# A change to a kernel

A Trainium2 kernel in raw Bass for eight cores. Each change is traced through the code before it is run; then its result is given, and at the end why.

## The inputs

The reference program's inputs, by name, type and shape, before any split over the cores:

~~~text
L0_attn_x: float32 [4, 2048, 2048]
L0_attn_Wq: float32 [2048, 1024]
L0_attn_Wk: float32 [2048, 1024]
L0_attn_Wkg1: float32 [2048, 16]
L0_attn_Wkg2: float32 [16, 1024]
L0_attn_bkg2: float32 [1024]
L0_attn_Wv: float32 [2048, 2048]
L0_attn_Wg: float32 [2048, 2048]
L0_attn_bg: float32 [2048]
L0_attn_Wo: float32 [2048, 2048]
L0_ffn_w_gate: float32 [8192, 2048]
L0_ffn_w_up: float32 [8192, 2048]
L0_ffn_w_down: float32 [2048, 8192]
~~~

## The kernel

This version passes the check below. Parts that the changes do not touch are left out, as marked.

~~~python
import contextlib
import numpy as np
import concourse.bass as bass
import concourse.mybir as mybir
from concourse.bass_utils import run_bass_kernel_spmd
F32 = mybir.dt.float32
BF16 = mybir.dt.bfloat16
FP16 = mybir.dt.float16
FP8 = mybir.dt.float8e4
I8T = mybir.dt.int8
AF = mybir.ActivationFunctionType
OP = mybir.AluOpType
AX = mybir.AxisListType
D = 2048
# ... lines 15 to 17 left out
TOK = 1024
NCH = TOK // CH
GA = 512
CPG = GA // CH
NG = TOK // GA
I8 = 8192
EPS = 1e-5
# ... lines 25 to 38 left out
NS = 32
RING = 6
SUMS_ATT = "av" * 5 + "vav" * 6 + "a" * (6 + 8 + 40 + 6)
class Own:
    def __init__(self, h, sem):
        self.h, self.sem, self.n, self.last, self.met = h, sem, {}, None, {}
    def __call__(self, instr, sem=None):
        sem = self.sem if sem is None else sem
        self.n[sem.name] = self.n.get(sem.name, 0) + 1
        self.last = (sem, self.n[sem.name])
        instr.then_inc(sem, 1)
        return self.last
    def wait(self):
        if self.last:
            self.h.wait_ge(*self.last)
    def need(self, tok):
        if tok and self.met.get(tok[0].name, 0) < tok[1]:
            self.met[tok[0].name] = tok[1]
            self.h.wait_ge(*tok)
def gate_up_order():
    alone, both = list(range(NS)), list(range(NS, 64))
    steps = [("g", oc, (0,)) for oc in alone] + [("g", oc, (0, 1)) for oc in both]
    for a, b in zip(alone, both):
        steps += [("u", b, (0, 1)), ("u", a, (0,))]
    steps.append(("g", 0, (1,)))
    for oc in alone[1:]:
        steps += [("g", oc, (1,)), ("u", oc - 1, (1,))]
# ... lines 66 to 72 stand in the diff
        table.append([(k + i, g) for i, g in enumerate(grps)])
        k += len(grps)
    return table, k
UNITS, NUNIT = unit_table()
LAST_UNIT = [max(k for us in UNITS for k, g in us if g == gg) for gg in range(2)]
FIRST_UP = min(s for s in range(NGU) if STEPS_GU[s][0] == "u")
FIRST_1 = min(s for s in range(NGU) if 1 in STEPS_GU[s][2])
FIRST_C = max(s for s in range(NGU) if 0 in STEPS_GU[s][2]) + 1
# ... lines 81 to 87 stand in the diff
        self.n, self.what, self.entry, self.pos = n, what, entry, pos
        self.eng, self.count, self.slot, self.prev = eng, count, slot, prev
        self.nth = prev.nth + 1 if prev else 1
        self.col = 64 * (what[0] == "u") + what[1]
def entry_table():
    ents, at_step, jobs, first = [], [], [], {}
# ... lines 94 to 100 stand in the diff
        turn[0] += 1
        jobs.append(Job(len(jobs), what, entry, entry.i if entry else len(ents) - 1, eng, count[eng],
                        slot, last.get(slot)))
        last[slot] = jobs[-1]
    def add_sum(eng, slots):
        what = next(sums)
        sums_left[what[0]] -= 1
        add_job(what, None, eng, slots)
    def add(what, step, slots):
        e = Entry(len(ents), what, step)
        ents.append(e)
        if what in first:
            e.of = first[what]
            e.of.stored = True
        else:
            first[what] = e
            add_job(what, e, "t", slots)
            e.job = jobs[-1]
        return e
    for eng in SUMS_ATT:
# ... lines 121 to 133 stand in the diff
            elif sums_left["d"] and not sums_left["u"] and dma + JOB <= pe:
# ... lines 135 to 159 stand in the diff
            ns[e.slot] += 1
            e.nstore = ns[e.slot]
        if e.of is not None:
            nl[e.slot] += 1
            e.nload = nl[e.slot]
    return ents, at_step, jobs
ENTS, ENT_AT, JOBS = entry_table()
SUMS, FJOBS = JOBS[:len(SUMS_ATT)], JOBS[len(SUMS_ATT):]
def sums_done(kind, eng):
# ... lines 169 to 178 stand in the diff
    assert min(s for s in range(NSTEP) for j in jobs_of_step(s)
               if j.what[0] == "gud"[m] and j.entry) > STEP_SUM[m] + 1
class Transform:
    def __init__(self, n, nq, rot, t_had, vfree, afree, base, prep=None):
        self.n, self.nq = n, nq
        self.t_stats, self.t_xh, self.t_tr = prep or ([], [], [])
        self.had = [t_had + q for q in range(nq)]
# ... lines 186 to 190 left out
        def rec(lo, m):
# ... lines 192 to 196 left out
            for i in range(m // 2):
                a, b = lo + i, lo + m // 2 + i
                sa, sb = idx[a], idx[b]
                self.pairs.append((sa, sb, spare, lo + m - 1, m == nq))
                idx[a], spare = spare, sa
        rec(0, nq)
        self.idx, self.spare = idx, spare
        self.finals = [x for p in self.pairs if p[4] for x in (p[2], p[1])]
        self.free = [spare, self.M] + self.A
        self.b_hb, self.b_fw, self.b_ab, self.b_mx, self.b_bc, self.b_q = base
        np_, na = len(self.pairs), nq
        self.t_pair, self.t_abs, self.t_max = [None] * np_, [None] * na, [None] * na
        t, ip, ia, im = t_had, 0, 0, 1
        while im < na:
            vb, ab = vfree(t), afree(t)
            while ip < np_ and vb > 0 and self.had[self.pairs[ip][3]] < t:
                self.t_pair[ip] = t
                ip, vb = ip + 1, vb - 2.6
            while im < na and vb > 0 and self.t_abs[im] is not None and self.t_abs[im] < t:
                self.t_max[im] = t
                im, vb = im + 1, vb - 1.3
            while ia < na and ab > 0:
                p = np_ - na // 2 + ia // 2
                if self.t_pair[p] is None or self.t_pair[p] >= t:
                    break
                if ia >= 2 and self.t_max[max(1, ia - 2)] is None:
                    break
                self.t_abs[ia] = t
                ia, ab = ia + 1, ab - 2.0
# ... lines 226 to 231 left out
        vb, ab = vfree(t), afree(t)
        while len(self.t_qc) < nq:
            while len(self.t_q) < nq and vb > 0 and (len(self.t_q) < 4 or
                                                     len(self.t_qc) > len(self.t_q) - 4):
                self.t_q.append(t)
                vb -= 2.4
            while len(self.t_qc) < len(self.t_q) and ab > 0 and self.t_q[len(self.t_qc)] <= t:
                self.t_qc.append(t)
                ab -= 2.0
            t += 1
            vb, ab = vfree(t), afree(t)
        self.t_end = t
XF = [
    Transform(0, 4, 4, -13, lambda t: 9.0, lambda t: 9.0, (8, 0, 0, 0, 0, 0),
              ([-22 + 2 * c for c in range(4)], [-21 + 2 * c for c in range(4)],
# ... lines 247 to 255 stand in the diff
assert DOWN_FIRST or XF[2].t_bc + 2 < STEP_SUM[2] and STEP_SUM[2] + 2 < NGU
def wo_order(G, u):
    if G:
# ... lines 259 to 277 left out
def build():
# ... lines 279 to 296 left out
    y_out = nc.dram_tensor("y", [TOK, D], F32, kind="ExternalOutput").ap()
    tern_gu = nc.dram_tensor("tern_gu", [2 * NS * 128, D], FP8, kind="Internal").ap()
    tern_d = nc.dram_tensor("tern_d", [64 * 128, D], FP8, kind="Internal").ap()
    x1_d = nc.dram_tensor("x1_d", [TOK, D], BF16, kind="Internal").ap()
    top = contextlib.ExitStack()
    RA = lambda name, shape, dt: top.enter_context(nc.sbuf_tensor(name, shape, dt))
    SEM = lambda name: top.enter_context(nc.semaphore(name))
# ... lines 304 to 314 left out
    bst = RA("bst", [128, CPG, 24], F32)
    mv = RA("mv", [128, CPG, 2], F32)
    rstd = RA("rstd", [128, CPG], F32)
    bstw = RA("bstw", [128, CPG, 24], F32)
    mvw = RA("mvw", [128, CPG, 2], F32)
    rstdw = RA("rstdw", [128, CPG], F32)
# ... lines 321 to 324 left out
    deq8 = [RA(f"deq8_{g}", [128, CPG], F32) for g in range(2)]
# ... lines 326 to 332 left out
    KB = 1024
    O_X, O_R, O_P0, O_K, O_Q0, O_Q1 = 0, 32 * KB, 64 * KB, 96 * KB, 128 * KB, 144 * KB
    O_W, O_M = 160 * KB, 184 * KB
# ... lines 336 to 341 left out
    wfb = [AT(f"wfb{i}", [128, D], F32, off) for i, off in enumerate(
        [O_W + 8 * KB * i for i in range(3)] + [O_X + 8 * KB * i for i in range(4)] + [O_M + 8 * KB])]
    tq = [AT(f"tq{i}", [128, 16, 128], FP8, O_M + 2 * KB * ((i - 2) % RING + (4 if i < 2 else 0)))
# ... lines 345 to 386 left out
    a_t = [AT(f"a_t{c}", [128, D], FP16, O_M + 4 * KB * c) for c in range(CPG)]
    ps = [top.enter_context(nc.psum_tensor(f"ps{i}", [128, 512], F32)) for i in range(8)]
# ... lines 389 to 394 left out
        [quad(P2[g], q) for q in range(16)] + [quad(xq[g], q).bitcast(FP16) for q in range(4)]
        for g in range(2)]
    XQ_DST = [[quad(xq[g], q) for q in range(4)] for g in range(2)] + [
# ... lines 398 to 405 stand in the diff
    s_wkf, s_wk = [SEM(f"wk_loaded{i}") for i in range(3)], [SEM(f"wk_cast{i}") for i in range(2)]
    s_lv, s_lr, s_lx = SEM("ln_var"), SEM("ln_rstd"), SEM("ln_done")
    s_xtp, s_xte = SEM("x_transposed"), SEM("x_transposed_copied")
# ... lines 409 to 425 left out
    s_wo = [SEM(f"wo_loaded{b}") for b in range(4)]
    s_wm, s_we = SEM("wo_mm"), SEM("wo_evacuated")
    s_xl = [SEM(f"x_res_loaded{g}") for g in range(2)]
# ... lines 429 to 435 stand in the diff
    s_tl = [SEM(f"tern_loaded{i}") for i in range(RING)]
    s_gu, s_gue, s_sig, s_sg = SEM("gu_mm"), SEM("gu_evacuated"), SEM("g_sigmoid"), SEM("g_silu")
    s_dn, s_dnb, s_dev = SEM("dn_tile_used"), SEM("dn_bank_done"), SEM("dn_evacuated")
    s_pv, s_pr, s_xh = SEM("prep_var"), SEM("prep_rstd"), SEM("xhat_ready")
    s_hb, s_hbe = SEM("had_bank_done"), SEM("had_bank_evacuated")
    s_fw, s_ab, s_mx = SEM("butterfly_final"), SEM("abs_done"), SEM("max_taken")
    s_mr, s_mtp = SEM("max_ready"), SEM("max_transposed")
# ... lines 443 to 455 stand in the diff
            return
        prev = ENTS[e.i - RING]
        if prev.step is not None:
            h.wait_ge(*used(prev.step))
        if prev.stored:
            h.wait_ge(s_st[prev.slot], 16 * prev.nstore)
    def job_loaded(h, j):
        h.wait_ge(s_wfl[j.slot], 16 * j.nth)
    def wait_job(h, j):
        h.wait_ge({"a": s_wab, "v": s_wav, "t": s_ter}[j.eng], j.count)
    def copy_of(what):
        kind, i = what
        if kind == "d":
            return tern_d[i * 128:(i + 1) * 128, :]
        r = 2 * i + "gu".index(kind)
        return tern_gu[r * 128:(r + 1) * 128, :]
# ... lines 472 to 487 left out
    def tensor_program(t):
# ... lines 489 to 642 left out
        def gates(e, n):
            r, h, oc, half = RU[("g", e, n)], 2 * e + n // 4, n // 2 % 2, n % 2
# ... lines 645 to 723 left out
        def wo_part(G, u, js):
            cb, ci = wo_order(G, u)
# ... lines 726 to 731 left out
        def wo_unit(G, u):
            if G == 0 and u in (4, 8, 9):
                t.wait_ge(s_wo[wo_order(G, u)[0]], 16)
            t.wait_ge(s_we, 16 * G + u - 3)
# ... lines 736 to 771 left out
        def hadamard_quad(x, q):
            src = SLOTS[x.n][q]
            if q == 0:
                if x.n < 2:
                    t.wait_ge(s_hbe, x.b_hb)
                else:
                    t.wait_ge(s_gue, LAST_UNIT[x.n - 2] + 1)
# ... lines 779 to 803 left out
        def beside(step):
            for x in XF:
                for c, at in enumerate(x.t_tr):
                    if at == step:
# ... lines 808 to 816 left out
        def wait_tile(e):
            if e.job is not None:
                t.wait_ge(s_ter, e.job.count)
            else:
                t.wait_ge(s_tl[e.slot], 16 * e.nload)
        def gate_up(step):
# ... lines 823 to 870 stand in the diff
            v.memset(tile[:], 1.0)
        for i, val in enumerate(CVALS):
            ms = v.memset(cst_t[:, i:i + 1], val)
        ms.then_inc(s_set, 1)
        def x_stats(n):
            v.wait_ge(s_xin[n % 2], 16 * (n // 2 + 1))
            if n >= 1:
                own.wait()
            for i in range(4):
                own(v.bn_stats(out=bst[:, 0, 6 * i:6 * i + 6],
                               in_=xin[n % 2][:, i * 512:(i + 1) * 512]))
            own.wait()
            if n >= 2:
                v.wait_ge(s_lx, n - 1)
            own(v.bn_aggr(out=mvx[:, n % 2, :], in_=bst[:, 0, :]), s_lv)
        def x_norm(n):
# ... lines 887 to 889 left out
            v.tensor_scalar(out=xhat_dst(n), in0=xin[n % 2][:], scalar1=mvx[:, n % 2, 0:1],
                            scalar2=rstdx[:, n % 2:n % 2 + 1], op0=OP.subtract,
                            op1=OP.mult).then_inc(s_lx, 1)
# ... lines 893 to 897 left out
        def k_decay(n, half):
# ... lines 899 to 901 left out
            v.tensor_tensor(out=kp[:, c, half * 512:(half + 1) * 512], in0=ps[half][:, 0:512],
                            in1=dec_of(n, half)[:], op=OP.mult).then_inc(s_kpe[half], 1)
# ... lines 904 to 913 left out
        v.tensor_tensor(out=wkg2_t[64:65, :], in0=bk_tmp[64:65, :], in1=wkg2_t[64:65, :],
                        op=OP.subtract).then_inc(s_set, 1)
# ... lines 916 to 946 left out
        own.wait()
        own(v.memset(rmask[:, :, 0:1], 0.0))
        own.wait()
        def decay_scan(h):
# ... lines 951 to 953 left out
            v.tensor_tensor_scan(out=gkc[:].rearrange("p c f -> p (c f)"),
                                 data0=rmask[:].rearrange("p c f -> p (c f)"), data1=gkln[:],
                                 initial=0.0, op0=OP.mult, op1=OP.add).then_inc(s_sc, 1)
        decay_scan(0)
        for h in range(H):
# ... lines 959 to 961 left out
            for half in range(2):
                m = 2 * h + half
                v.wait_ge(s_qm, m + 1)
                v.tensor_tensor(out=kq[:, h, 4 * half:4 * half + 4, 1, :],
# ... lines 966 to 968 left out
                                op=OP.mult).then_inc(s_qe, 1)
            v.wait_ge(s_ke, 2 * h + 2)
            v.tensor_tensor(out=kq[:, h, :, 0, :], in0=kq[:, h, :, 0, :],
                            in1=e3[:].rearrange("p (c f) -> p c f", c=NCH),
                            op=OP.mult).then_inc(s_ked, 1)
# ... lines 974 to 983 left out
        def gates(e, n):
            r, h, oc, half = RU[("g", e, n)], 2 * e + n // 4, n // 2 % 2, n % 2
            dst = P_T[half][:, pj(half, 2 * h + oc), :]
            v.wait_ge(s_sig2, 8 * e + n + 1)
            v.scalar_tensor_tensor(out=dst, in0=ps[r % 3][:, 0:512],
                                   scalar=bg_c[:, 2 * h + oc:2 * h + oc + 1], in1=dst, op0=OP.add,
                                   op1=OP.mult).then_inc(s_re, 1)
        def block(e, r):
# ... lines 992 to 996 left out
            v.tensor_tensor(out=amT[:, n % 2].rearrange("p c h f -> p (c h) f"),
                            in0=ps[3][:, 0:512].rearrange("p (c f) -> p c f", c=4),
                            in1=mask_t[:, None, :].to_broadcast([128, 4, CH]),
                            op=OP.mult).then_inc(s_amk, 1)
# ... lines 1001 to 1030 left out
        def o_aggr(e):
            own.wait()
# ... lines 1033 to 1085 left out
        def wo_stats(G, u):
            cb, ci = wo_order(G, u)
            v.wait_ge(s_we, 16 * G + u + 1)
            a = a_t[ci % 2 if G else ci]
            own(v.bn_stats(out=bstw[:, ci, 6 * cb:6 * cb + 6], in_=a[:, cb * 512:(cb + 1) * 512]))
            if cb == 3:
                own.wait()
                own(v.bn_aggr(out=mvw[:, ci, :], in_=bstw[:, ci, :]), s_av)
        def x1_sum(G, ci):
            a = a_t[ci % 2 if G else ci]
            v.wait_ge(s_ar, 4 * G + ci + 1)
            tok = own(v.tensor_scalar(out=a[:], in0=a[:], scalar1=mvw[:, ci, 0:1],
# ... lines 1098 to 1109 left out
        def weight_scales(n):
# ... lines 1111 to 1114 left out
            own.wait()
# ... lines 1116 to 1122 left out
        def clamp(e):
            v.wait_ge(s_wsc, e.job.count)
# ... lines 1125 to 1127 left out
            v.tensor_scalar(out=tq[e.slot][:].rearrange("p j c -> p (j c)"),
                            in0=wfb[e.job.slot][:].bitcast(I8T)[:, 0:D], scalar1=1.0, scalar2=-1.0,
                            op0=OP.min, op1=OP.max, saturate=False).then_inc(s_ter, 1)
# ... lines 1131 to 1133 left out
        def aggregate(c, sem=None):
            own.wait()
            own(v.bn_aggr(out=mv[:, c, :], in_=bst[:, c, :]), sem)
        def xhat(x, c):
            v.wait_ge(s_pr, x.n * CPG + c + 1)
            if x.n == 1 and c == 0:
                v.wait_ge(s_xq, 4)
            v.tensor_scalar(out=xh[c], in0=x_res[:, x.n * CPG + c, :], scalar1=mv[:, c, 0:1],
                            scalar2=rstd[:, c:c + 1], op0=OP.subtract,
                            op1=OP.mult).then_inc(s_xh, 1)
# ... lines 1144 to 1161 left out
        def fold(x):
            m = SLOTS[x.n][x.M]
            own.wait()
            own(v.tensor_tensor(out=m[:, 0:1024], in0=m[:, 0:1024], in1=m[:, 1024:2048], op=OP.max))
            own.wait()
            own(v.tensor_tensor(out=m[:, 0:512], in0=m[:, 0:512], in1=m[:, 512:1024], op=OP.max),
                s_mr)
        def diag(x, i, col):
            d = SLOTS[x.n][x.M if i else x.spare].bitcast(F32)[:, 512:1024]
            own.wait()
# ... lines 1172 to 1175 left out
        def columns(x):
# ... lines 1177 to 1180 left out
            own.wait()
            if x.n < 2:
                own(v.tensor_scalar(out=am1[g][:], in0=amx[:], scalar1=CW2 / HS, scalar2=EPS,
                                    op0=OP.mult, op1=OP.max))
                own.wait()
                own(v.reciprocal(out=kcol[:], in_=am1[g][:]))
                own.wait()
# ... lines 1188 to 1193 left out
            else:
                own(v.tensor_tensor(out=amx[:], in0=amx[:], in1=am1[g][:], op=OP.mult))
                own.wait()
                own(v.tensor_scalar(out=gcol[:], in0=amx[:], scalar1=CW8 / HS, scalar2=EPS,
                                    op0=OP.mult, op1=OP.max))
                own.wait()
                own(v.reciprocal(out=kcol[:], in_=gcol[:]))
                own.wait()
                own(v.tensor_tensor(out=kcol[:], in0=kcol[:], in1=am1[g][:], op=OP.mult))
                own.wait()
# ... lines 1204 to 1206 left out
                own(v.tensor_scalar(out=deq8[g][:], in0=gcol[:], scalar1=s127[:, 2:3], scalar2=None,
                                    op0=OP.mult, op1=OP.bypass))
        def bcast_copy(x, i):
            v.wait_ge(s_bc, x.b_bc + i + 1)
            dst = bc_g[x.n][:] if i else SLOTS[x.n][x.spare].bitcast(F32)[:, 0:512]
            tok = own(v.tensor_copy(out=dst, in_=bank7[:, 0:512]), s_bcc)
            if i == 0:
                scaled[x.n] = tok
        def quantise(x, i):
            own.need(scaled[x.n])
            if i >= 4:
                v.wait_ge(s_xq, x.b_q + i - 3)
            S = SLOTS[x.n]
            k = S[x.spare].bitcast(F32)[:, 0:512]
            v.tensor_tensor(out=int8_tile(x, i).rearrange("p (j f) -> p j f", j=4),
# ... lines 1222 to 1246 stand in the diff
                for c, at in enumerate(x.t_stats):
                    if at == step:
                        x1_sum(x.n, c)
                        own.wait()
                        stats(x_res[:, x.n * CPG + c, :], c)
                        aggregate(c, s_pv)
                for c, at in enumerate(x.t_xh):
                    if at == step:
# ... lines 1255 to 1273 left out
        def silu(keep):
            while len(pending) > keep:
                n, P, tok = pending.pop(0)
                v.wait_ge(s_sig, n + 1)
                own.need(tok)
                silu_at[0] = own(v.tensor_tensor(out=P, in0=P, in1=sig_scr[n % 4][:], op=OP.mult), s_sg)
        silu_at, n_gate = [None], [0]
        def gate_up(step):
# ... lines 1282 to 1289 stand in the diff
                P = P2[g][:, oc, :]
                v.wait_ge(s_gu, k + 1)
                if kind == "g":
                    tok = own(v.tensor_tensor(out=P, in0=ps[k % 4][:, 0:512], in1=bc_g[g][:],
                                              op=OP.mult), s_gue)
                    pending.append((n_gate[0], P, tok))
                    n_gate[0] += 1
                    silu(1)
                else:
                    own.need(silu_at[0])
                    own(v.scalar_tensor_tensor(out=P, in0=ps[k % 4][:, 0:512], scalar=s127[:, 1:2],
                                               in1=P, op0=OP.mult, op1=OP.mult), s_gue)
        for step in range(WO0, 0):
# ... lines 1303 to 1309 left out
        for step in range(NSTEP):
# ... lines 1311 to 1316 left out
            for j in jobs_of_step(step):
                if j.entry:
                    clamp(j.entry)
# ... lines 1320 to 1333 stand in the diff
        sums = iter([j for j in SUMS if j.eng == "a"])
        def weight_abs(j):
            job_loaded(s, j)
            w = wfb[j.slot][:]
# ... lines 1338 to 1342 left out
        def x_rstd(n):
# ... lines 1344 to 1346 left out
            own(s.activation(out=rstdx[:, n % 2:n % 2 + 1], in_=mvx[:, n % 2, 1:2], func=AF.Ln,
                             bias=EPS))
            own.wait()
            own(s.activation(out=rstdx[:, n % 2:n % 2 + 1], in_=rstdx[:, n % 2:n % 2 + 1],
                             func=AF.Exp, scale=-0.5), s_lr)
        def x_transposed(n):
            c = x_chunk(n)
            for half in range(2):
# ... lines 1355 to 1357 left out
                s.activation(out=xT[:, half * 8:half * 8 + 8, c * 128:(c + 1) * 128],
                             in_=psb[4 + half].rearrange("p (j f) -> p j f", j=8),
                             func=AF.Copy).then_inc(s_xte, 1)
        def gate_ln(n, half):
# ... lines 1362 to 1364 left out
            own.wait()
            if n >= 2:
                s.wait_ge(s_lm, 2 * (n - 1))
            s.activation(out=gk[n % 2][:, half * 512:(half + 1) * 512], in_=ps[6][:, 0:512],
                         func=AF.Ln, bias=1.0).then_inc(s_gk, 1)
        def decay(n, half):
# ... lines 1371 to 1376 left out
            s.activation(out=dec_of(n, half)[:], in_=ps[2 + half][:, 0:512], func=AF.Exp,
                         scale=-1.0 / 16.0, bias=-LN16).then_inc(s_dec, 1)
        own(s.activation(out=rstdx[:, 0:1], in_=cst_t[:, 1:2], func=AF.Ln, bias=EPS))
        own.wait()
# ... lines 1381 to 1407 left out
        for q in range(32):
# ... lines 1409 to 1414 left out
            s.activation(out=Z[:, 4 * half:4 * half + 4, j, :],
                         in_=ps[q % 4][:, 0:512].rearrange("p (h f) -> p h f", h=4),
                         func=AF.Copy).then_inc(s_ze, 1)
# ... lines 1418 to 1421 left out
        def gate_own(h):
# ... lines 1423 to 1430 left out
            own.wait()
# ... lines 1432 to 1435 left out
        def decays(h):
# ... lines 1437 to 1442 left out
            s.activation(out=dl[:, 8 * h:8 * h + 8], in_=gkc[:, :, CH - 1], func=AF.Exp,
                         scale=-1.0 / 16.0).then_inc(s_e, 1)
        for m in range(16):
            h, half = m // 2, m % 2
            s.wait_ge(s_km, m + 1)
            s.activation(out=kq[:, h, 4 * half:4 * half + 4, 0, :],
                         in_=ps[m % 4][:, 0:512].rearrange("p (c f) -> p c f", c=4),
                         func=AF.Copy).then_inc(s_ke, 1)
# ... lines 1451 to 1461 left out
        def o_copy(e, c):
            n = 8 * e + c
            s.wait_ge(s_om, n + 1)
            s.activation(out=o_h[:, 2 * e:2 * e + 2, c, :],
                         in_=ps[6 + n % 2][:, 0:512].rearrange("p (h f) -> p h f", h=2),
                         func=AF.Copy).then_inc(s_oe, 1)
        def gate_sig(e, n):
            r, h, oc, half = RU[("g", e, n)], 2 * e + n // 4, n // 2 % 2, n % 2
# ... lines 1470 to 1475 left out
        def o_rstd(e):
            s.wait_ge(s_ov, e + 1)
            own(s.activation(out=rstdo[:], in_=mvo[:, :, 1], func=AF.Ln, bias=EPS))
            own.wait()
# ... lines 1480 to 1493 left out
        def wo_copy(G, u):
            cb, ci = wo_order(G, u)
# ... lines 1496 to 1498 left out
            s.activation(out=a_t[ci % 2 if G else ci][:, cb * 512:(cb + 1) * 512],
                         in_=ps[u % 4][:, 0:512], func=AF.Copy).then_inc(s_we, 1)
            if cb == 3:
                wo_rstd(4 * G + ci)
        def wo_rstd(n):
            s.wait_ge(s_av, n + 1)
            col = slice(n % 4, n % 4 + 1)
            own(s.activation(out=rstdw[:, col], in_=mvw[:, col, 1], func=AF.Ln, bias=EPS))
            own.wait()
            own(s.activation(out=rstdw[:, col], in_=rstdw[:, col], func=AF.Exp, scale=-0.5), s_ar)
        bank16 = psh[4:7]
        def scale(j):
            job_loaded(s, j)
            m = "gud".index(j.what[0])
            s.wait_ge(s_sc2, m + 1)
# ... lines 1514 to 1523 stand in the diff
                s.wait_ge(s_xh, c + 1)
            own(s.activation(out=rstd[:, c:c + 1], in_=mv[:, c, 1:2], func=AF.Ln, bias=EPS))
            own.wait()
            own(s.activation(out=rstd[:, c:c + 1], in_=rstd[:, c:c + 1], func=AF.Exp, scale=-0.5), s_pr)
        def transposed(x, c):
            for half in range(2):
                u = x.n * 24 + 2 * c + half
                s.wait_ge(s_hb, u + 1)
                s.activation(out=P2[1][:, 48 + half * 8:56 + half * 8, c * 128:(c + 1) * 128],
                             in_=bank16[u % 3].rearrange("p (j f) -> p j f", j=8),
                             func=AF.Copy).then_inc(s_hbe, 1)
        def hadamard_out(x, q):
            for jo in range(4):
                u = x.b_hb + 4 * q + jo
                s.wait_ge(s_hb, u + 1)
                s.activation(out=SLOTS[x.n][x.out[q]][:, jo * 512:(jo + 1) * 512],
                             in_=ps[4 + u % 3][:, 0:512], func=AF.Copy).then_inc(s_hbe, 1)
# ... lines 1541 to 1546 left out
        def widen(x, i):
            s.wait_ge(s_q8, x.b_q + i + 1)
            s.activation(out=XQ_DST[x.n][i], in_=int8_tile(x, i), func=AF.Copy).then_inc(s_xq, 1)
# ... lines 1550 to 1567 left out
        for step in range(WO0, 0):
# ... lines 1569 to 1577 left out
        for step in range(NSTEP):
            for j in jobs_of_step(step):
                scale(j) if j.entry else weight_abs(j)
            beside_first(step)
            if step < NGU:
                if STEPS_GU[step][0] == "g":
                    for k, g in UNITS[step]:
                        s.wait_ge(s_gue, k + 1)
                        if n_gate >= 4:
                            s.wait_ge(s_sg, n_gate - 3)
# ... lines 1588 to 1608 stand in the diff
        p.dma_start(out=wkg1_t[:], in_=wkg1.rearrange("p (j c) -> p j c", j=16)
                    ).then_inc(s_cst[0], 16)
        p.dma_start(out=UL[:], in_=c_hf[:, 384:640]).then_inc(s_cst[0], 16)
# ... lines 1612 to 1667 left out
        p.dma_start(out=rows(x1_d), in_=x_res[:]).then_inc(s_x1s, 16)
        for j in FJOBS:
            e = j.entry
            if e and e.stored:
# ... lines 1672 to 1691 stand in the diff
            if n >= 2:
                y.wait_ge(s_lx, n - 1)
# ... lines 1694 to 1698 left out
        def load_job(j):
            if j.prev:
                wait_job(y, j.prev)
            if j.slot not in seen and 3 <= j.slot < 7:
                y.wait_ge(s_x1s, 16)
                y.wait_ge(s_xh, 8)
            if j.slot not in seen and j.slot == 7:
                y.wait_ge(s_gue, NUNIT)
                y.wait_ge(s_sg, 2 * 64)
            seen.add(j.slot)
            kind, i = j.what
            y.dma_start(out=wfb[j.slot][:], in_=src[kind][i * 128:(i + 1) * 128, :]
                        ).then_inc(s_wfl[j.slot], 16)
# ... lines 1712 to 1729 left out
        njob = 0
        for n in range(8):
# ... lines 1732 to 1734 left out
            for _ in range(2 if n >= 3 else 0):
                load_job(JOBS[njob])
                njob += 1
        for n in range(12, 16):
            load_job(JOBS[njob])
            load_job(JOBS[njob + 1])
            load_job(JOBS[njob + 2])
            njob += 3
            load_x(n)
# ... lines 1744 to 1758 stand in the diff
        block.vector(vector_program)
        block.scalar(scalar_program)
# ... lines 1761 to 1764 left out
def stage_shared(inp):
# ... lines 1766 to 1769 left out
    after = (jj > ii).astype(np.float32)
    bias = f(inp["L0_attn_bkg2"]).reshape(1, 1024)
# ... lines 1772 to 1822 left out
~~~

## The check

Each version is built for the chip and then run in the instruction-level simulator with its race detector on. The run must end, and the outputs must be finite and agree with the reference within bounds. A version can fail by a data race, a semaphore race, a deadlock, NaN or inf, wrong values, a read of memory that it has not written, or a refusal by the build. The simulator fills memory that was never written with NaN and refuses most reads of bytes that still belong to an earlier tile. The race detector takes semaphore waits and drains, with what follows from them, as order. Queue order serves between TensorE's matmuls and transposes, except in the row-tile case below; on another engine it does not order a compute instruction's write after an earlier compute instruction's read, whatever the distance. It also counts as data races, when nothing orders them, two engines on one PSUM bank and 32-partition quadrant, reads included; two matmuls from different row tiles of one tiling mode into one bank and quadrant; and two Pool instructions in which different Q7 cores both read or both write the same 16 partitions, the cores being counted from each operand's start partition. A wait on an engine's compute instruction covers its earlier compute instructions. Most reads of SBUF or PSUM bytes last written under another tensor's name are refused, padding included.

## Change 1, to the kernel above

~~~diff
--- before.py
+++ after.py
@@ -66,7 +66,8 @@
     return steps + [("u", NS - 1, (1,))]
 STEPS_GU = gate_up_order()
 NGU = len(STEPS_GU)
-NSTEP = NGU + 128
+DN1, DNJ, LAST = NGU + 48, NGU + 96, NGU + 106
+NSTEP = NGU + 112
 def unit_table():
     table, k = [], 0
     for kind, oc, grps in STEPS_GU:
@@ -81,7 +82,7 @@
 T8, T9 = FIRST_C + 1, NGU + 2
 class Entry:
     def __init__(self, i, what, step):
-        self.i, self.slot, self.what, self.step = i, i % RING, what, step
+        self.i, self.slot, self.what, self.step, self.at = i, i % RING, what, step, step
         self.job, self.of, self.stored, self.nstore, self.nload = None, None, False, 0, 0
 class Job:
     def __init__(self, n, what, entry, pos, eng, count, slot, prev):
@@ -94,7 +95,7 @@
     count, last, turn = {"a": 0, "v": 0, "t": 0}, {}, [0]
     sums = iter([(kind, i) for kind in "gud" for i in range(64)])
     sums_left = {"g": 64, "u": 64, "d": 64}
-    JOB, COPY = 3.35, 0.84
+    JOB, COPY, EARLY = 3.35, 0.84, 16
     def add_job(what, entry, eng, slots):
         count[eng] += 1
         slot = slots[turn[0] % len(slots)]
@@ -121,13 +122,15 @@
         add_sum(eng, (0, 1, 2))
     pe, dma, nd, sd = 0.0, 0.0, 0, None
     for s, (kind, oc, grps) in enumerate(STEPS_GU):
-        slots = (0, 1, 2) if s < 10 or s >= FIRST_C - 2 else (0, 1, 2, 3, 4, 5, 6)
+        slots = (0, 1, 2) if s < 10 or s >= FIRST_C + 24 else (0, 1, 2, 5, 6)
+        if 10 <= s < FIRST_C - 2:
+            slots = (0, 1, 2, 3, 4, 5, 6)
         new = (kind, oc) not in first
         at_step.append(add((kind, oc), s, slots))
         dma = max(dma, pe - 8.0) + (JOB + COPY * (oc < NS) if new else COPY)
         pe = max(pe, dma - 8.0) + 3.45 * len(grps) + (3.6 if T8 <= s < T8 + 16 else 0.0)
         n = 0
-        while n < len(grps) and s >= NS - 2:
+        while n < len(grps) and s >= NS + 2:
             if sums_left["u"] and (dma + JOB <= pe or sums_left["u"] > FIRST_UP - 6 - s):
                 add_sum("a", slots)
                 dma += JOB
@@ -135,25 +138,16 @@
                 add_sum("a", slots)
                 dma += JOB
                 sd = s
-            elif sd and not sums_left["d"] and s > sd + 3 and dma + JOB + COPY <= pe:
-                add(("d", nd), None, slots)
+            elif nd < EARLY and sd and not sums_left["d"] and s > sd + 3 and dma + JOB + COPY <= pe:
+                add(("d", 3 * nd), None, slots)
+                ents[-1].at = s
                 nd += 1
                 dma += JOB + COPY
             else:
                 break
             n += 1
-    for s in range(128):
-        slots = (0, 1, 2, 7)
-        if s >= nd and s < 64:
-            nd = s + 1
-            dma += JOB
-        at_step.append(add(("d", s % 64), NGU + s, slots))
-        dma = max(dma, pe - 8.0) + COPY
-        pe += 3.9
-        if nd < 64 and dma + JOB + COPY <= pe:
-            add(("d", nd), None, slots)
-            nd += 1
-            dma += JOB + COPY
+    for s in range(112):
+        at_step.append(add(("d", s % 48 if s < 96 else s - 48), NGU + s, (0, 1, 2, 7)))
     ns, nl = [0] * RING, [0] * RING
     for e in ents:
         if e.stored:
@@ -169,10 +163,12 @@
     return max([j.count for j in JOBS if j.entry is None and j.eng == eng and
                 "gud".index(j.what[0]) <= "gud".index(kind)], default=0)
 def upto(step):
-    return ENT_AT[min(step + 2, NSTEP - 1)].i + 1
+    return ENT_AT[min(step + (3 if step >= 10 else 2), NSTEP - 1)].i + 1
 def jobs_of_step(step):
     lo = upto(step - 1) if step > -1 else 0
     return [j for j in FJOBS if lo <= j.pos < upto(step)]
+def copies_after(step):
+    return [e for e in ENTS if e.of is not None and ENTS[e.i - RING].at + 1 == step]
 STEP_SUM = [None] + [1 + max(s for s in range(NGU) for j in jobs_of_step(s)
                              if j.entry is None and j.what[0] == kind) for kind in "ud"]
 for m in (1, 2):
@@ -247,9 +243,9 @@
                [-20 + 2 * c for c in range(4)])),
     Transform(1, 4, 4, 4, lambda t: 1.7, lambda t: 1.7, (32, 4, 4, 3, 2, 4),
               ([-12 + 4 * c for c in range(4)], [1, 1, 2, 2], [2, 2, 3, 3])),
-    Transform(2, 16, 2, T8, lambda t: 5.3 if t < T8 + 16 else 2.2, lambda t: 2.0,
+    Transform(2, 16, 2, T8, lambda t: 5.3 if t < T8 + 16 else 2.4, lambda t: 2.0,
               (48, 8, 8, 6, 4, 8)),
-    Transform(3, 16, 2, T9, lambda t: 5.3 if t < T9 + 16 else 3.4, lambda t: 2.5,
+    Transform(3, 16, 2, T9, lambda t: 5.3 if t < T9 + 16 else 2.4, lambda t: 2.0,
               (112, 24, 24, 21, 5, 24))]
 assert XF[0].t_end <= 0 and XF[1].t_end < FIRST_1 and STEP_SUM[1] > XF[1].t_bc + 2
 DOWN_FIRST = STEP_SUM[2] + 2 < XF[2].t_col
@@ -398,8 +394,10 @@
         [SLOTS[2 + g][XF[2 + g].idx[q]].bitcast(BF16) for q in range(16)] for g in range(2)]
     y_t = [[SLOTS[2 + g][XF[2 + g].free[c]] for c in range(CPG)] for g in range(2)]
     late = [SLOTS[2][XF[2].idx[q]] for q in range(16)]
-    x1_t = [[late[g * 4 + c].bitcast(BF16) for c in range(CPG)] for g in range(2)]
-    out_t = [[late[8 + 2 * c + h].bitcast(F32) for h in range(2)] for c in range(CPG)]
+    x1_t = [[wfb[c // 2][:].bitcast(BF16)[:, c % 2 * D:(c % 2 + 1) * D] for c in range(CPG)],
+            [late[c].bitcast(BF16) for c in range(CPG)]]
+    out_t = [[wfb[(2, 7)[c % 2]][:, h * 1024:(h + 1) * 1024] for h in range(2)] for c in range(CPG)]
+    out_t += [[late[4 + 2 * c + h].bitcast(F32) for h in range(2)] for c in range(CPG)]
     own_v, own_a = SEM("own_vector"), SEM("own_scalar")
     s_cst, s_set = [SEM(f"consts{i}") for i in range(2)], SEM("setup_vector")
     s_xin = [SEM(f"x_loaded{i}") for i in range(2)]
@@ -429,7 +427,7 @@
     s_av, s_ar, s_x1 = SEM("attn_var"), SEM("attn_rstd"), SEM("x1_ready")
     s_wab, s_wav = SEM("weight_abs"), SEM("weight_abs_vector")
     s_sr, s_sm, s_sc2 = SEM("stat_red"), SEM("stat_mm"), SEM("stat_scale")
-    s_x1s, s_x1l = SEM("x1_saved"), SEM("x1_loaded")
+    s_x1s, s_x1l = SEM("x1_saved"), [SEM(f"x1_loaded{i}") for i in range(8)]
     s_wfl = [SEM(f"wf_loaded{i}") for i in range(8)]
     s_wsc, s_ter = SEM("weight_scaled"), SEM("weight_ternary")
     s_st = [SEM(f"tern_stored{i}") for i in range(RING)]
@@ -443,13 +441,14 @@
     s_dg, s_bc, s_bcc = SEM("diag_ready"), SEM("bcast_mm"), SEM("bcast_copied")
     s_q8, s_xq = SEM("q_int8"), SEM("q_bf16")
     s_fv, s_fr, s_fo = SEM("final_var"), SEM("final_rstd"), SEM("final_sum")
-    s_yst = SEM("y_stored")
+    s_yst = [SEM(f"y_stored{i}") for i in range(8)]
     def used(step):
         if step < NGU:
             return s_gu, UNITS[step][-1][0] + 1
         d = step - NGU
         if d % 16 == 15:
             return s_dnb, (d // 16 + 1) * 4
+        assert step < LAST
         return s_dn, d // 16 * 15 + d % 16 + 1
     def wait_slot(h, e):
         if e.i < RING:
@@ -823,48 +822,58 @@
             e = ENT_AT[step]
             wait_tile(e)
             for k, g in UNITS[step]:
-                if k >= 4:
-                    t.wait_ge(s_gue, k - 3)
+                t.wait_ge(s_gue, k - 3) if k >= 4 else t.wait_ge(s_we, 29 + k)
                 for j in range(16):
                     if j % 4 == 0 and step in (0, FIRST_1):
                         t.wait_ge(s_xq, 4 * g + j // 4 + 1)
                     mm = t.matmul(out=ps[k % 4][:, 0:512], lhsT=tq[e.slot][:, j, :],
                                   rhs=xq[g][:, j, :], start=(j == 0), stop=(j == 15))
                 mm.then_inc(s_gu, 1)
+        def down_part(step, g, tok, bank):
+            k4 = (step - NGU) % 16
+            w = tq[ENT_AT[step].slot][:].rearrange("p j c -> p (j c)")
+            for kk in range(4):
+                mm = t.matmul(out=ps[bank][:, 0:512],
+                              lhsT=XQ_DST[2 + g][k4][:, kk * 512 + tok * 128:
+                                                     kk * 512 + tok * 128 + 128],
+                              rhs=w[:, kk * 512:(kk + 1) * 512], start=(k4 == 0 and kk == 0),
+                              stop=(k4 == 15 and kk == 3))
+            return mm
         def down(step):
-            e = ENT_AT[step]
-            d = step - NGU
-            g, cb, k4 = d // 64, d // 16 % 4, d % 16
-            wait_tile(e)
-            if cb == 0:
-                t.wait_ge(s_xq, 8 + 16 * g + k4 + 1)
-            w = tq[e.slot][:].rearrange("p j c -> p (j c)")
-            for tok in range(CPG):
-                if k4 == 0:
-                    if d == 0:
-                        t.wait_ge(s_gue, NUNIT)
-                    else:
-                        t.wait_ge(s_dev, (d // 16 - 1) * 4 + tok + 1)
-                for kk in range(4):
-                    mm = t.matmul(out=ps[tok][:, 0:512],
-                                  lhsT=XQ_DST[2 + g][k4][:, kk * 512 + tok * 128:
-                                                         kk * 512 + tok * 128 + 128],
-                                  rhs=w[:, kk * 512:(kk + 1) * 512], start=(k4 == 0 and kk == 0),
-                                  stop=(k4 == 15 and kk == 3))
-                if k4 == 15:
-                    mm.then_inc(s_dnb, 1)
+            b, k4 = (step - NGU) // 16, (step - NGU) % 16
+            wait_tile(ENT_AT[step])
+            if b in (0, 3):
+                t.wait_ge(s_xq, 8 + 16 * (b // 3) + k4 + 1)
+            for g in range(2) if b == 6 else (b // 3,):
+                for tok in range(CPG):
+                    if k4 == 0 and b == 0:
+                        t.wait_ge(s_gue, NUNIT - 3 + tok)
+                    elif k4 == 0 and b != 3:
+                        t.wait_ge(s_dev, 4 * (0, 0, 1, 2, 2, 3, 4 + g)[b] + tok + 1)
+                    mm = down_part(step, g, tok, tok + 4 * (b in (3, 5) or g and b == 6))
+                    if k4 == 15:
+                        mm.then_inc(s_dnb, 1)
             if k4 < 15:
                 mm.then_inc(s_dn, 1)
+        def down_last():
+            for g in range(2):
+                for tok in range(CPG):
+                    for step in range(LAST, NSTEP):
+                        if g == 0 and tok == 0:
+                            wait_tile(ENT_AT[step])
+                        mm = down_part(step, g, tok, 4 * g + tok)
+                    mm.then_inc(s_dnb, 1)
         weight_sums(0)
         for step in range(WO0 + 4, 0):
             beside(step)
             wo_unit(step >= WO1, step - (WO1 if step >= WO1 else WO0))
-        for step in range(NSTEP):
+        for step in range(LAST):
             beside(step)
             for n in (1, 2):
                 if step == STEP_SUM[n] + 1:
                     weight_sums(n)
             gate_up(step) if step < NGU else down(step)
+        down_last()
     def vector_program(v):
         own = Own(v, own_v)
         for tile in (t1p[0], t1p[1], t1o):
@@ -1222,25 +1231,25 @@
                             in0=S[x.idx[i]].rearrange("p (j f) -> p j f", j=4),
                             in1=k.unsqueeze(1).to_broadcast([128, 4, 512]),
                             op=OP.mult).then_inc(s_q8, 1)
-        def final_stats(g, cb):
-            v.wait_ge(s_dev, (g * 4 + cb + 1) * CPG)
-            for c in range(CPG):
-                own(v.bn_stats(out=bst[:, c, 6 * cb:6 * cb + 6],
+        bsty, mvy, rstdy = (bst, bstw), (mv, mvw), (rstd, rstdw)
+        def final_stats(g, cb, toks):
+            for c in toks:
+                v.wait_ge(s_dev, (24 if cb == 3 else g * 12 + 4 * cb) + (4 * g if cb == 3 else 0) + c + 1)
+                own(v.bn_stats(out=bsty[g][:, c, 6 * cb:6 * cb + 6],
                                in_=y_t[g][c][:, cb * 512:(cb + 1) * 512]))
-            if cb == 3:
-                own.wait()
-                for c in range(CPG):
-                    own(v.bn_aggr(out=mv[:, c, :], in_=bst[:, c, :]), s_fv if c == CPG - 1 else None)
+                if cb == 3:
+                    own.wait()
+                    own(v.bn_aggr(out=mvy[g][:, c, :], in_=bsty[g][:, c, :]), s_fv)
         def final_sum(g, c):
-            v.wait_ge(s_fr, g + 1)
-            tok = own(v.tensor_scalar(out=y_t[g][c], in0=y_t[g][c], scalar1=mv[:, c, 0:1],
-                                      scalar2=rstd[:, c:c + 1], op0=OP.subtract, op1=OP.mult))
-            v.wait_ge(s_x1l, 16 * 2 * CPG)
-            if g:
-                v.wait_ge(s_yst, 16 * 2 * CPG)
+            v.wait_ge(s_fr, 4 * g + c + 1)
+            tok = own(v.tensor_scalar(out=y_t[g][c], in0=y_t[g][c], scalar1=mvy[g][:, c, 0:1],
+                                      scalar2=rstdy[g][:, c:c + 1], op0=OP.subtract, op1=OP.mult))
+            v.wait_ge(s_x1l[4 * g + c], 16)
+            if g == 0 and c >= 2:
+                v.wait_ge(s_yst[c - 2], 32)
             own.need(tok)
             for h in range(2):
-                own(v.tensor_tensor(out=out_t[c][h], in0=y_t[g][c][:, h * 1024:(h + 1) * 1024],
+                own(v.tensor_tensor(out=out_t[4 * g + c][h], in0=y_t[g][c][:, h * 1024:(h + 1) * 1024],
                                     in1=x1_t[g][c][:, h * 1024:(h + 1) * 1024], op=OP.add), s_fo)
         def beside(step):
             for x in XF:
@@ -1282,8 +1291,8 @@
             kind, oc, _ = STEPS_GU[step]
             if step == FIRST_C:
                 v.wait_ge(s_x1s, 16)
-                for slot in range(3, 7):
-                    wait_job(v, [j for j in JOBS if j.slot == slot][-1])
+            if step >= FIRST_C and kind == "g" and oc % 8 == 0:
+                wait_job(v, [j for j in JOBS if j.slot == 3 + oc // 8][-1])
             if step in (FIRST_UP, NGU - 1):
                 silu(0)
             for k, g in UNITS[step]:
@@ -1320,14 +1329,13 @@
             if step < NGU:
                 gate_up(step)
                 continue
-            d = step - NGU - 16
+            d = step - NGU - 17
             if d >= 0 and d % 16 == 0:
-                final_stats(d // 64, d // 16 % 4)
-            if d - 48 in (6, 8, 10, 12):
-                final_sum(0, (d - 48 - 6) // 2)
-        final_stats(1, 3)
-        for c in range(CPG):
-            final_sum(1, c)
+                final_stats(d // 48, d // 16 % 3, range(CPG))
+        for g in range(NG):
+            for c in range(CPG):
+                final_stats(g, 3, (c,))
+                final_sum(g, c)
     def scalar_program(s):
         own = Own(s, own_a)
         s.wait_ge(s_set, 1)
@@ -1514,10 +1522,20 @@
             w = wfb[j.slot][:]
             s.activation(out=w.bitcast(I8T)[:, 0:D], in_=w, func=AF.Copy,
                          scale=is_col[:, m:m + 1]).then_inc(s_wsc, 1)
-        def inv_std(sem):
-            own(s.activation(out=rstd[:], in_=mv[:, :, 1], func=AF.Ln, bias=EPS))
+        def final_rstd(g, c):
+            s.wait_ge(s_fv, 4 * g + c + 1)
+            r, m = (rstd, rstdw)[g][:, c:c + 1], (mv, mvw)[g][:, c, 1:2]
+            own(s.activation(out=r, in_=m, func=AF.Ln, bias=EPS))
             own.wait()
-            own(s.activation(out=rstd[:], in_=rstd[:], func=AF.Exp, scale=-0.5), sem)
+            own(s.activation(out=r, in_=r, func=AF.Exp, scale=-0.5), s_fr)
+        def evacuate(g, tok, cb, bank):
+            s.activation(out=y_t[g][tok][:, cb * 512:(cb + 1) * 512], in_=ps[bank][:, 0:512],
+                         func=AF.Copy, scale=deq8[g][:, tok:tok + 1]).then_inc(s_dev, 1)
+        def load_copy(e):
+            wait_slot(s, e)
+            s.wait_ge(s_st[e.of.slot], 16 * e.of.nstore)
+            s.dma_start(out=tq[e.slot][:].rearrange("p j c -> p (j c)").bitcast(BF16),
+                        in_=copy_of(e.what).bitcast(BF16)).then_inc(s_tl[e.slot], 16)
         def prep_rstd(x, c):
             s.wait_ge(s_pv, x.n * CPG + c + 1)
             if x.n:
@@ -1588,21 +1606,19 @@
                         s.activation(out=sig_scr[n_gate % 4][:], in_=P2[g][:, STEPS_GU[step][1], :],
                                      func=AF.Sigmoid).then_inc(s_sig, 1)
                         n_gate += 1
-            else:
-                d = step - NGU
-                g, cb = d // 64, d // 16 % 4
-                if d % 16 == 15:
-                    for tok in range(CPG):
-                        s.wait_ge(s_dnb, d // 16 * 4 + tok + 1)
-                        s.activation(out=y_t[g][tok][:, cb * 512:(cb + 1) * 512],
-                                     in_=ps[tok][:, 0:512], func=AF.Copy,
-                                     scale=deq8[g][:, tok:tok + 1]).then_inc(s_dev, 1)
-                if d == 64 + 4:
-                    s.wait_ge(s_fv, 1)
-                    inv_std(s_fr)
+            elif (step - NGU) % 16 == 15 and step < DNJ:
+                b = (step - NGU) // 16
+                for tok in range(CPG):
+                    s.wait_ge(s_dnb, b * 4 + tok + 1)
+                    evacuate(b // 3, tok, b % 3, tok + 4 * (b in (3, 5)))
             beside_last(step)
-        s.wait_ge(s_fv, 2)
-        inv_std(s_fr)
+            for e in copies_after(step):
+                load_copy(e)
+        for g in range(NG):
+            for tok in range(CPG):
+                s.wait_ge(s_dnb, 24 + 4 * g + tok + 1)
+                evacuate(g, tok, 3, 4 * g + tok)
+                final_rstd(g, tok)
     def gpsimd_program(p):
         p.dma_start(out=im_t[:], in_=c_bf).then_inc(s_cst[0], 16)
         p.dma_start(out=hi_t[:], in_=c_hf[:, 0:384]).then_inc(s_cst[0], 16)
@@ -1672,20 +1688,6 @@
                 p.wait_ge(s_ter, j.count)
                 p.dma_start(out=copy_of(e.what), in_=tq[e.slot][:].rearrange("p j c -> p (j c)")
                             ).then_inc(s_st[e.slot], 16)
-        p.wait_ge(s_x1s, 16)
-        p.wait_ge(s_dnb, 16)
-        for g in range(NG):
-            for c in range(CPG):
-                p.dma_start(out=x1_t[g][c], in_=x1_d[(g * CPG + c) * 128:(g * CPG + c + 1) * 128, :]
-                            ).then_inc(s_x1l, 16)
-        for g in range(NG):
-            for c in range(CPG):
-                for h in range(2):
-                    p.wait_ge(s_fo, (g * CPG + c) * 2 + h + 1)
-                    p.dma_start(out=y_out[(g * CPG + c) * 128:(g * CPG + c + 1) * 128,
-                                          h * 1024:(h + 1) * 1024],
-                                in_=out_t[c][h]).then_inc(s_yst, 16)
-        p.wait_ge(s_yst, 16 * 2 * CPG * NG)
     def sync_program(y):
         def load_x(n):
             c = x_chunk(n)
@@ -1744,15 +1746,32 @@
         while njob < len(SUMS):
             load_job(JOBS[njob])
             njob += 1
-        for e in ENTS:
-            if e.of is not None:
-                wait_slot(y, e)
-                y.wait_ge(s_st[e.of.slot], 16 * e.of.nstore)
-                y.dma_start(out=tq[e.slot][:].rearrange("p j c -> p (j c)"), in_=copy_of(e.what)
-                            ).then_inc(s_tl[e.slot], 16)
-            while njob < len(JOBS) and JOBS[njob].pos <= e.i:
-                load_job(JOBS[njob])
-                njob += 1
+        while njob < len(JOBS):
+            load_job(JOBS[njob])
+            njob += 1
+        def load_x1(g, c):
+            r = (g * CPG + c) * 128
+            y.dma_start(out=x1_t[g][c], in_=x1_d[r:r + 128, :]).then_inc(s_x1l[4 * g + c], 16)
+        def store_y(g, c):
+            r = (g * CPG + c) * 128
+            for h in range(2):
+                y.wait_ge(s_fo, (g * CPG + c) * 2 + h + 1)
+                y.dma_start(out=y_out[r:r + 128, h * 1024:(h + 1) * 1024], in_=out_t[4 * g + c][h]
+                            ).then_inc(s_yst[4 * g + c], 16)
+        y.wait_ge(s_x1s, 16)
+        y.wait_ge(s_ter, JOBS[-1].count)
+        for c in range(CPG):
+            load_x1(0, c)
+        for c in range(CPG):
+            store_y(0, c)
+            if c == 2:
+                y.wait_ge(s_dnb, 24 + CPG)
+                for c1 in range(CPG):
+                    load_x1(1, c1)
+        for c in range(CPG):
+            store_y(1, c)
+        for i in range(2 * CPG):
+            y.wait_ge(s_yst[i], 32)
     with top:
         block = top.enter_context(nc.Block())
         block.tensor(tensor_program)
~~~

### Trace

1. The diff, in order.
 - Constants: `DN1, DNJ, LAST = NGU + 48, NGU + 96, NGU + 106`, and `NSTEP = NGU + 112`.
 - `Entry` gains `at`. `entry_table` gets new slot sets, an `EARLY` of 16, and 112 down entries in place of 128.
 - `upto` looks three steps ahead from step 10. `copies_after` is new.
 - `XF[2]` vfree goes 2.2 to 2.4. `XF[3]` vfree goes 3.4 to 2.4 and afree 2.5 to 2.0.
 - `x1_t`, `out_t`: group 0 moves to `wfb`. `s_x1l` and `s_yst` become lists of eight.
 - Tensor: `down` uses banks 0-3 or 4-7, `down_last` is new, and units 0-3 wait on `s_we`.
 - Vector: per-group statistics, per-chunk finals, and slot waits at `FIRST_C` spread out.
 - Scalar: `final_rstd`, `evacuate`, and `load_copy`, which moves from the sync queue.
 - Pool loses the x1 loads and y stores; sync gains them.

2. Step numbers. `gate_up_order` gives 32 + 32 gate steps, 64 paired up steps, then 1 + 62 + 1: `NGU` = 192, `FIRST_UP` = 64, `FIRST_1` = 32, `FIRST_C` = 128, `NUNIT` = 32 + 64 + 96 + 64 = 256. So `T8` = 129, `T9` = 194, `DN1` = 240, `DNJ` = 288, `LAST` = 298, `NSTEP` = 304.

3. Do the sums still end ahead of their consumers? `SUMS_ATT` has 10 + 18 + 60 = 88, leaving 40 "u" sums. They are forced from step 34, two a step, then about one a step, and end at 58. With the longer lookahead their position is handled at step 55, so `STEP_SUM[1]` = 56. The first "u" entry is handled at 61, above 57. The "d" entries start only at `s > sd + 3`, so the same assertion holds for them with a few steps over.

4. PSUM banks of `down`. Blocks 0, 1, 2, 4 and 6/g0 use banks 0-3; blocks 3, 5 and 6/g1 use 4-7. The table `(0, 0, 1, 2, 2, 3, 4 + g)[b]` gives:
 - b=1: s_dev 1+tok, the evacuation of b=0.
 - b=2: 5+tok. b=4: 9+tok, the evacuation of b=2.
 - b=5: 13+tok, the evacuation of b=3 on bank 4+tok.
 - b=6: 17+tok for g=0 (b=4) and 21+tok for g=1 (b=5).
 These match. Block 3 has no `s_dev` wait. Banks 4-7 were last used by the fourth transform, and `s_xq` 25 follows its evacuations. The reuse is covered, provided that wait can be met.

5. `used(step)`: the last entry is step 303 and its ring predecessor 297, so `assert step < LAST` holds. For b=6, `s_dn` is 90 + k4 + 1, one increment per step, which agrees. `down_last` starts no group again, since its k4 runs 10 to 15.

6. When can `s_xq` 25 be met? `down` has `if b in (0, 3): t.wait_ge(s_xq, 8 + 16 * (b // 3) + k4 + 1)`. At step 240, b=3 and k4=0, so TensorE waits for 25. Values 9 to 24 come from `XF[2]`; 25 is `widen(x, 0)` of `XF[3]`. Its time comes from the scheduler in `Transform`, whose budgets changed.

7. `XF[3]` pairs. `had[q] = 194 + q`, so quad 15 is at 209 and is usable from t = 210 (`had < t`). A 16-quad butterfly has 32 pairs. Those whose block holds quad 15 number 1 + 2 + 4 + 8 = 15, so at least 15 remain at 210. The budget is then 2.4: one pair costs 2.6 and leaves -0.2. Fifteen pairs take steps 210 to 224, and no maximum fits beside them. The lines of `rec` that recurse are left out; the count is that of a full 16-point transform.

8. `XF[3]` maxima. Absolute values 0 and 1 are placed early, but ia = 2 requires `t_max[1]`, first placed at 225. The scalar budget 2.0 - 2.0 = 0 allows one `t_abs` a step: abs 2 at 225, abs 3 at 226, middle abs 8 at 231, last abs 15 at 238. A maximum needs `t_abs < t`, so max 2 is at 226 and max 15 at 239. The loop therefore ends no earlier than step 239.

9. After that come the fold, the transpose of the maxima, `columns`, the diagonal, the broadcast matmul, `bcast_copy`, `quantise` and `widen`. The lines assigning those steps are left out. They are a chain alternating between VectorE and TensorE, in separate fields `t_col` and `t_bc`, and start at about 240. The first `t_q` should land a few steps later, near 244.

10. Could the engines run ahead of TensorE and close this? TensorE runs `beside(step)` and then `down(step)` in its program. Any broadcast matmul scheduled after step 240 stands behind `down(240)`, which waits on `s_xq` 25. That value needs `widen(XF[3], 0)`, after `quantise` (`s_q8`), after `bcast_copy`, which does `v.wait_ge(s_bc, x.b_bc + i + 1)`. Only that TensorE matmul raises `s_bc`, so the cycle closes.

11. Suppose the omitted lines fit every TensorE part into `beside(240)`. Scalar must then reach the widen. After step 241 it runs `copies_after(241)`, whose predecessor has `at` = 240; `load_copy` waits for `used(240)`, which is `down(240)` itself. So the widen would have to be scheduled no later than 241, two steps after the last maximum. The chain in step 9 hardly fits. This new scalar wait is a second route to the same stop.

12. The same calculation for `XF[2]`: pairs 145 to 159, maxima 160 to 174, first quantise near 179, needed at 192. That closes with room. With 3.4 and 2.5, `XF[3]` took two pairs a step from 210 and up to two absolute values, so it ended in the 220s, and its old consumer was at step 256. The new one is needed 16 steps earlier and runs about 15 steps slower.

13. Remaining places. `x1_t[0]` lies in `wfb` 0 and 1, loaded after `s_ter` reaches the last job's count, so after the clamp reads. Output tiles in `wfb[2]` and `wfb[7]` are guarded by `s_yst[c - 2]` at 32. Each x1 load has its own semaphore. Group 1's x1 loads wait for `s_dnb` 28, past the last group-0 matmuls on `late`. `final_stats` of cb 3 waits for 24 + 4g + c + 1, the order of the last evacuations. These close.

14. Weighing. The bank table, ring and final stores hold. The block-3 wait at step 240 asks for a quantised quad whose maxima are not all taken before step 239 and whose broadcast matmul appears to stand behind that same wait. It does not depend on timing. The only reservation is the omitted step assignments. The forecast is that TensorE, VectorE and ScalarE wait on each other for ever.

Verdict before the run: it deadlocks (chance of passing: 10 in 100).

### Result

The version deadlocked.

~~~text
DeadlockException: Deadlock detected!
simulate(): machine quiescent with 5 timeline(s) still parked — deadlock:
  Core 0: ACT waits for PE, PE waits for ACT.
  Core 0: ACT is stuck at I-18842 (EventSemaphore, just before kernel.py:1537): dn_tile_used (Sem215) is 45 and must be >= 46. PE I-10873 (Matmult, kernel.py:836) would add 1, but comes 16 instructions after I-10857, where PE is stuck; 54 more instructions would add to it.
  Core 0: PE is stuck at I-10857 (EventSemaphore, just before kernel.py:836): q_bf16 (Sem232) is 24 and must be >= 25. ACT I-18846 (Activation, kernel.py:1567) would add 1, but comes 4 instructions after I-18842, where ACT is stuck; 15 more instructions would add to it.
  Core 0: DVE is stuck at I-15810 (EventSemaphore, just before kernel.py:1188): max_transposed (Sem227) is 3 and must be >= 4. PE I-10880 (Matmult, kernel.py:793) would add 1, but comes 23 instructions after I-10857, where PE is stuck.
  Core 0: SP is stuck at I-20191 (EventSemaphore, just before kernel.py:1712): weight_ternary (Sem198) is 176 and must be >= 177. DVE I-15885 (TensorScalarPtr, kernel.py:1137) would add 1, but comes 75 instructions after I-15810, where DVE is stuck; 15 more instructions would add to it.
  Core 0: PL is stuck at I-20280 (EventSemaphore, just after kernel.py:1689): barrier_Pool_Activation_PE_DVE_SP_gather (Sem96) is 0 and must be >= 4. ACT I-20271 (Drain, just after kernel.py:1530) would add 1, but comes 279 instructions after I-18842, where ACT is stuck; 3 more instructions would add to it.
~~~

## Trying a fix

Steps 6 to 11 found it: PE stands in `down(240)` at `q_bf16` 24 of 25, ACT in `load_copy` at `dn_tile_used` 45 of 46, DVE before the maxima transpose. `XF[3]`'s lowered budgets set it off; the repair must schedule its widened quads before step 240.

~~~diff
--- before.py
+++ after.py
@@ -246,5 +246,5 @@
     Transform(2, 16, 2, T8, lambda t: 5.3 if t < T8 + 16 else 2.4, lambda t: 2.0,
               (48, 8, 8, 6, 4, 8)),
-    Transform(3, 16, 2, T9, lambda t: 5.3 if t < T9 + 16 else 2.4, lambda t: 2.0,
+    Transform(3, 16, 2, T9, lambda t: 5.3 if t < T9 + 16 else 3.4, lambda t: 2.5,
               (112, 24, 24, 21, 5, 24))]
 assert XF[0].t_end <= 0 and XF[1].t_end < FIRST_1 and STEP_SUM[1] > XF[1].t_bc + 2
~~~

With 3.4 and 2.5 the last pair falls at step 217 and the last maximum at 224, fifteen steps earlier, so the first widen likely moves from 242 to 227, and all sixteen precede 240. The waits of blocks 3 to 6 then follow earlier evacuations. No buffer or count changes. The risk is a fault in the later blocks or in the final stores, which this stop kept from running; their printed waits appear complete. Chance of passing: 84 in 100.

The patched version passed the check.

The pass confirms that the restored `XF[3]` budgets remove the deadlock and that the later blocks and final stores hold; it was not run on a chip. This cures the fault and gives up only the lowered budgets. "before step 240" is too strict: quad k4 is needed at 240 + k4. The pair, maximum and widen steps rest on left-out lines. An assertion tying `XF[3]` to `DN1` would catch a repeat.

## Why change 1 failed

Rule, from the code and the message: a producer must not stand behind a wait that its own result satisfies. Before the change `XF[3]` had budgets 3.4 and 2.5, its first consumer was step 256, and the slot reloads waited on the sync queue, apart from `widen`. A chip would hang too, because each engine runs its own stream in order and these waits are in the program.

The trace in hindsight. The forecast was right. Steps 7, 8 and 10 decided it. Their arithmetic (224, 238, 239) recounts correctly.

Step 9: "near 244" is false. Had the first widen been at 244, the copies after 242 and 243 would stand between it and the blocked wait. It is 4 instructions behind, so both it and the first quantise are at 242 or earlier. Step 12's "near 179" for `XF[2]` is the same guess 65 steps earlier and is late too, by the same code and budgets; its conclusion, room before 192, stands. That step's "ended in the 220s" holds only of the maxima of the old `XF[3]` (224): sixteen quads, widened at most two a step after that, end in the 230s, still before step 256.

Step 10 named the broadcast matmul; VectorE was stopped earlier, at `max_transposed`, whose matmul likewise follows `down(240)`. Its cycle through TensorE is real.

Step 11's "second route" is the ACT and PE pair that the message names.

Steps 7, 9, 10 and 11 rested partly on left-out lines for `rec` and the step assignments; the result settles the doubt in step 14. The failing run did not get past step 240, so it could not test what steps 4, 5 and 13 say of the later blocks and the final stores. The patched version ran through them and passed.

To carry over. When a change brings a consumer forward or cuts the step budgets that place its producer, recompute the producer's last steps by hand. Then check that no engine meets a wait, including one in a newly moved slot reload, ahead of an instruction needed to satisfy it.
